# Conditional expert layer with gated mixing and a reaction-diffusion step

A Trainium2 kernel in raw Bass, and a series of changes to it. Each change is traced through the code, then its result is given.

The kernel sorts 128 samples by expert into 14 units of eight and 7 of four, runs each unit through its expert, and runs every sample through two shared experts. Two short passes on each sample's first row give the shared outputs that the gate reads; after the expert passes, 16 tiles of shared passes mix the outputs and apply the reaction and the two second differences. Weights land in `RW` or `EO` and are cut into a high part by the scalar engine and a low part by the vector engine or gpsimd, so that three products stand in for one fp32 product. Products go through four `ring` banks and four `acc` banks of PSUM. Each engine runs its own list of instructions, and counted semaphores alone order work between engines and transfers.

## The inputs

The reference program's inputs, by name, type and shape:

~~~text
x: float32 [128, 64, 256]
itok_B_0_2: int32 [128]
condB_zX: float32 [128]
condB_zY: float32 [128]
condB_zR: float32 [128]
L0_cond_wi: float32 [5, 256, 1024]
L0_cond_wo: float32 [5, 1024, 256]
L0_cond_swi: float32 [2, 256, 1024]
L0_cond_swo: float32 [2, 1024, 256]
L0_cond_g1: float32 [768, 256]
L0_cond_g2: float32 [256, 3]
~~~

## The kernel

This version passes the check below.

~~~python
from contextlib import ExitStack
import concourse.bass as bass
from concourse import mybir
F32 = mybir.dt.float32
F32R = mybir.dt.float32r
I32 = mybir.dt.int32
ALU = mybir.AluOpType
ACT = mybir.ActivationFunctionType
AX_X = mybir.AxisListType.X
NS, S, D, F, E = 128, 64, 256, 1024, 5
NC = F // 128
NBIG, NSMALL = 14, 7
NU = NBIG + NSMALL
NSLOT = 8 * NBIG + 4 * NSMALL
NT = NS // 8
RING = 4
NH = 4
LAG = 2
CUTS = {(0, 0): (0, 0), (0, 2): (0, 2), (0, 3): (0, 1), (0, 5): (0, 3), (0, 6): (1, 0), (0, 7): (1, 2),
        (1, 3): (1, 1), (1, 4): (2, 0), (1, 6): (2, 2), (1, 5): (1, 3)}
POOL_CUTS = {(0, 0), (0, 2)}
ROWS_AT = 3
class Count:
    def __init__(self, sem):
        self.sem = sem
        self.n = 0
    def up(self, k=1):
        self.n += k
        return self.n
def cond_resid_program(nc, x, itok, zx, zy, zr, wi, wo, swi, swo, g1, g2, out):
    eo_d = nc.dram_tensor("eo_scratch", (NS + NSLOT, S, D), F32, kind="Internal").ap()
    ctx = ExitStack()
    with ctx:
        def sb(name, shape, dt=F32, c=ctx):
            return c.enter_context(nc.sbuf_tensor(name, shape, dt))
        def sem(name):
            return Count(ctx.enter_context(nc.semaphore(name)))
        SWH = [sb(f"swh{i}", [128, 2, F], F32R) for i in range(2)]
        SWL = [sb(f"swl{i}", [128, 2, F], F32R) for i in range(2)]
        SWO = [sb(f"swo{i}", [128, NC, 2 * D], F32R) for i in range(2)]
        HH = sb("hh", [128, NH, 512], F32R)
        HL = sb("hl", [128, NH, 512], F32R)
        XH = [sb(f"xh{i}", [128, 2, 512], F32R) for i in range(2)]
        XL = [sb(f"xl{i}", [128, 2, 512], F32R) for i in range(2)]
        XF = sb("xf", [128, 2, 128])
        HF = sb("hf", [128, NH, 128])
        XS = [sb(f"xs{i}", [128, 4, D]) for i in range(2)]
        EO = [sb(f"eo{i}", [128, 4, D]) for i in range(2)]
        ident = sb("ident", [128, 128])
        ltri = sb("ltri", [128, 128])
        ones = sb("ones", [128, 128])
        rowi = sb("rowi", [128, NSLOT])
        b8 = sb("b8", [128, 128])
        outdef = sb("outdef", [1, NSLOT])
        pid = sb("pid", [128, 3], I32)
        pidf = sb("pidf", [128, 3])
        itk = sb("itk", [128, 1], I32)
        cols = sb("cols", [128, 3])
        tmp = sb("tmp", [128, 24])
        oneh = sb("oneh", [128, E])
        ci = sb("ci", [128, 3, E], I32)
        rows6 = sb("rows6", [128, 6, E])
        pick = sb("pick", [128, 5, E])
        picked = sb("picked", [128, 5])
        ranki = sb("ranki", [128, 2], I32)
        msel = sb("msel", [128, NSLOT])
        rowf = sb("rowf", [1, 2, NSLOT])
        tab = sb("tab", [1, 3, NSLOT], I32)
        S01 = sb("s01", [128, 2, D])
        gT = sb("gT", [128, 6, 128])
        g2s = sb("g2s", [128, 2, 3])
        sm = sb("sm", [128, 12])
        vals = sb("vals", [128, 6])
        WB = sb("wb", [128, 6, NT])
        NZ = sb("nz", [128, NT])
        C2 = sb("c2", [128, NT])
        with ExitStack() as early:
            EWH = [sb(f"ewh{i}", [128, 2, F], F32R, early) for i in range(2)]
            EWL = [sb(f"ewl{i}", [128, 2, F], F32R, early) for i in range(2)]
            EWO = [sb(f"ewo{i}", [128, NC, 2 * D], F32R, early) for i in range(2)]
            RW = [sb(f"rw{i}", [128, 1024], F32, early) for i in range(4)]
        EI = [sb(f"ei{i}", [128, 4, D]) for i in range(2)]
        Y = [sb(f"y{i}", [128, 6, D]) for i in range(2)]
        SS = sb("ss", [128, 4, D])
        QQ = sb("qq", [128, 4, D])
        OT = [sb(f"ot{i}", [128, 4, D]) for i in range(2)]
        g1s = sb("g1s", [128, 6, D])
        E0 = sb("e0", [128, D])
        z1 = sb("z1", [128, 2, 128])
        selb = sb("selb", [128, 128])
        wx = sb("wx", [128, 6, NT])
        mask16 = sb("mask16", [128, NT])
        ring = [ctx.enter_context(nc.psum_tensor(f"ring{i}", [128, 512], F32)) for i in range(RING)]
        acc = [ctx.enter_context(nc.psum_tensor(f"acc{i}", [128, 512], F32)) for i in range(4)]
        s_rp = sem("s_rp")
        s_ra = sem("s_ra")
        s_rf = sem("s_rf")
        s_h = sem("s_h")
        s_ap = sem("s_ap")
        s_aa = sem("s_aa")
        s_af = sem("s_af")
        s_ws = [[sem(f"s_ws{i}{p}") for p in range(4)] for i in range(2)]
        s_wx = [sem(f"s_wx{i}") for i in range(4)]
        s_wa = sem("s_wa")
        s_wd = sem("s_wd")
        s_wp = sem("s_wp")
        s_x = [sem(f"s_x{i}") for i in range(2)]
        s_st = [sem(f"s_st{i}") for i in range(2)]
        s_v = sem("s_v")
        s_q = sem("s_q")
        s_p = sem("s_p")
        s_it = sem("s_it")
        s_z = sem("s_z")
        s_g = sem("s_g")
        s_e0 = sem("s_e0")
        s_ei = [sem(f"s_ei{i}") for i in range(2)]
        s_hal = [sem(f"s_hal{i}") for i in range(2)]
        s_out = [sem(f"s_out{i}") for i in range(2)]
        pe, act, dve, sp, pool = [], [], [], [], []
        def wait(q, s, n):
            if n > 0:
                q.append(lambda e: e.wait_ge(s.sem, n))
        def vstep(fn, *waits):
            for s, n in waits:
                wait(dve, s, n)
            wait(dve, s_v, s_v.n)
            dve.append(lambda e: fn(e).then_inc(s_v.sem, 1))
            return s_v.up()
        def item_pe(fn, *waits):
            r = s_rp.n
            bank = ring[r % RING]
            wait(pe, s_rf, r - RING + 1)
            for s, n in waits:
                wait(pe, s, n)
            pe.append(lambda e: fn(e, bank).then_inc(s_rp.sem, 1))
            s_rp.up()
            return r
        def pool_step(fn):
            pool.append(lambda e: fn(e).then_inc(s_p.sem, 1))
            return s_p.up()
        v_pid = pool_step(lambda e: e.iota(pid[:, 0:1], [[1, 1]], base=0, channel_multiplier=1))
        pool_step(lambda e: e.memset(ones[:], 1.0))
        v_row = pool_step(lambda e: e.iota(rowi[:], [[1, NSLOT]], base=0, channel_multiplier=0,
                                           allow_small_or_imprecise_dtypes=True))
        wait(pool, s_p, s_p.n)
        v_ltri = pool_step(lambda e: e.affine_select(
            out=ltri[:], in_=ones[:], compare_op=ALU.is_ge, fill=0.0, base=-1,
            pattern=[[1, 128]], channel_multiplier=-1))
        v_ident = pool_step(lambda e: e.affine_select(
            out=ident[:], in_=ones[:], compare_op=ALU.is_equal, fill=0.0, base=0,
            pattern=[[-1, 128]], channel_multiplier=1))
        pool_step(lambda e: e.iota(b8[:], [[0, 16], [1, 8]], base=0, channel_multiplier=0,
                                   allow_small_or_imprecise_dtypes=True))
        v_const = pool_step(lambda e: e.iota(outdef[:], [[1, NSLOT]], base=NS, channel_multiplier=0,
                                             allow_small_or_imprecise_dtypes=True))
        def dma(q, s, to, of, *waits):
            for w, n in waits:
                wait(q, w, n)
            q.append(lambda e: e.dma_start(to, of).then_inc(s.sem, 16))
            return s.up(16)
        col = lambda a: a.rearrange("(p a) -> p a", a=1)
        dma(act, s_it, itk[:], col(itok))
        tile_x = {}
        tile_x[0] = dma(sp, s_x[0], XS[0][:, 0, :], x[:, 0, :])
        def perm_part1():
            T = lambda i: tmp[:, i:i + 1]
            vstep(lambda e: e.memset(cols[:, 1:2], 1.0))
            vstep(lambda e: e.memset(rows6[:, 3:5, 0:1], 0.0))
            vstep(lambda e: e.tensor_scalar(pid[:, 1:2], pid[:, 0:1], 7, None, ALU.bitwise_and), (s_p, v_pid))
            vstep(lambda e: e.tensor_scalar(pid[:, 2:3], pid[:, 0:1], 3, None, ALU.logical_shift_right))
            vstep(lambda e: e.tensor_copy(pidf[:], pid[:]))
            vstep(lambda e: e.tensor_copy(cols[:, 0:1], pidf[:, 0:1]))
            vstep(lambda e: e.tensor_copy(T(0), itk[:]), (s_it, 16))
            vstep(lambda e: e.tensor_scalar(T(1), T(0), 0.0, float(E), ALU.is_lt, ALU.mult))
            vstep(lambda e: e.tensor_tensor(T(2), T(0), T(1), ALU.add))
            vstep(lambda e: e.tensor_scalar(cols[:, 2:3], T(2), 0.0, float(E - 1), ALU.max, ALU.min))
            return vstep(lambda e: e.tensor_scalar(oneh[:], rowi[:, 0:E], cols[:, 2:3], None, ALU.is_equal),
                         (s_p, v_row))
        def perm_part2(r):
            bank = ring[r % RING]
            T = lambda i: tmp[:, i:i + 1]
            wait(dve, s_rp, r + 1)
            vstep(lambda e: e.tensor_copy(rows6[:, 5, :], bank[:, 0:E]))
            wait(dve, s_v, s_v.n)
            dve.append(lambda e: e.tensor_scalar(ci[:, 0, :], bank[:, E:2 * E], 3.0, None, ALU.add)
                       .then_inc(s_rf.sem, 1))
            s_rf.up()
            steps = []
            def later(fn, *waits):
                steps.append(lambda: vstep(fn, *waits))
            later(lambda e: e.tensor_scalar(ci[:, 1, :], ci[:, 0, :], 2, None, ALU.logical_shift_right),
                  (s_rf, s_rf.n))
            later(lambda e: e.tensor_scalar(ci[:, 2, :], ci[:, 0, :], 3, None, ALU.logical_shift_right))
            later(lambda e: e.tensor_copy(rows6[:, 0:2, :], ci[:, 1:3, :]))
            later(lambda e: e.scalar_tensor_tensor(rows6[:, 2, :], rows6[:, 1, :], -2.0, rows6[:, 0, :],
                                                   ALU.mult, ALU.add))
            for k in range(1, E):
                later(lambda e, k=k: e.tensor_tensor(rows6[:, 3:5, k:k + 1], rows6[:, 3:5, k - 1:k],
                                                     rows6[:, 1:3, k - 1:k], ALU.add))
            later(lambda e: e.tensor_tensor(T(3), rows6[:, 3, E - 1:E], rows6[:, 1, E - 1:E], ALU.add))
            later(lambda e: e.tensor_tensor(pick[:], rows6[:, 1:6, :],
                                            oneh[:].unsqueeze(1).to_broadcast([128, 5, E]), ALU.mult))
            later(lambda e: e.tensor_reduce(picked[:], pick[:], AX_X, ALU.add))
            pairs, before, odd, rank = (picked[:, a:a + 1] for a in (0, 2, 3, 4))
            later(lambda e: e.tensor_copy(ranki[:, 0:1], rank))
            later(lambda e: e.tensor_scalar(ranki[:, 1:2], ranki[:, 0:1], 2, None, ALU.logical_shift_right))
            later(lambda e: e.tensor_copy(T(4), ranki[:, 1:2]))
            later(lambda e: e.scalar_tensor_tensor(T(5), T(4), -4.0, rank, ALU.mult, ALU.add))
            later(lambda e: e.scalar_tensor_tensor(T(6), before, 2.0, T(4), ALU.mult, ALU.add))
            later(lambda e: e.scalar_tensor_tensor(T(7), T(3), 2.0, odd, ALU.mult, ALU.add))
            later(lambda e: e.tensor_tensor(T(8), T(6), T(7), ALU.subtract))
            later(lambda e: e.scalar_tensor_tensor(T(9), pairs, 2.0, T(4), ALU.mult, ALU.is_gt))
            later(lambda e: e.tensor_tensor(T(10), T(8), T(9), ALU.mult))
            later(lambda e: e.tensor_tensor(T(11), T(10), T(7), ALU.add))
            later(lambda e: e.scalar_tensor_tensor(T(12), T(11), 4.0, T(5), ALU.mult, ALU.add))
            later(lambda e: e.tensor_scalar(msel[:], rowi[:], T(12), None, ALU.is_equal))
            return steps
        def piece_src(a, b, p):
            if p < 2:
                return a[:, :, p * 512:(p + 1) * 512]
            return b[:, (p - 2) * 4:(p - 1) * 4, :]
        def wi_view(a):
            return a.rearrange("(k p) f -> p k f", p=128)
        def wo_view(b):
            return b.rearrange("(c p) d -> p c d", p=128)
        def raw(ws, p):
            flat = EO[p // 2][:].rearrange("q j d -> q (j d)") if (ws, p) in ((1, 0), (1, 2)) else RW[p][:]
            return flat.rearrange("q (k f) -> q k f", k=2) if p < 2 else \
                flat.rearrange("q (c d) -> q c d", c=4)
        def raw_free(ws, p):
            if ws == 0 or (ws, p) in ((1, 0), (1, 2)):
                return []
            old = ws - 2 if ws == 2 and p in (0, 2) else ws - 1
            waits = [cut[old, p]]
            if old < 2:
                g = 8 * old + (3 if p in (0, 2) else 7)
                waits.append((s_rp, item_of[g] + 1) if p < 2 else h_free[g])
            return waits
        def load_piece(ws, p, src):
            q = act if (ws, p) in ((1, 1), (1, 3)) else sp
            return dma(q, s_ws[ws][p], raw(ws, p), src, *raw_free(ws, p))
        cut = {}
        def cut_piece(ws, p, wt, free):
            wh, wl, woc = wt
            if p < 2:
                hi, lo = wh[:, :, p * 512:(p + 1) * 512], wl[:, :, p * 512:(p + 1) * 512]
            else:
                hi, lo = woc[:, (p - 2) * 4:(p - 1) * 4, 0:D], woc[:, (p - 2) * 4:(p - 1) * 4, D:2 * D]
            wait(act, *((s_ws[ws][p], 16) if ws < 2 else (s_wx[p], 16 * (ws - 1))))
            wait(act, s_ap, free)
            act.append(lambda e: e.activation(hi, raw(ws, p), ACT.Copy).then_inc(s_wa.sem, 1))
            q, s = (pool, s_wp) if (ws, p) in POOL_CUTS else (dve, s_wd)
            wait(q, s_wa, s_wa.up())
            q.append(lambda e: e.tensor_tensor(lo, raw(ws, p), hi.bitcast(F32), ALU.subtract).then_inc(s.sem, 1))
            cut[ws, p] = (s, s.up())
        xt_item = {}
        xt_free = {}
        def transpose_items(tile, kind):
            slot = tile % 2
            src = XS[slot]
            hi, lo = XH[slot], XL[slot]
            def item(blocks):
                def go(e, bank):
                    for k, j, c in blocks:
                        m = e.transpose(bank[:, c:c + 128], src[:, j, k * 128:(k + 1) * 128], ident[:])
                    return m
                def run():
                    r = item_pe(go, (s_x[slot], tile_x[tile]), (s_p, v_ident))
                    bank = ring[r % RING]
                    xt_item[tile] = r
                    if kind == "pre":
                        wait(dve, s_rp, r + 1)
                        dve.append(lambda e: e.tensor_copy(XF[:].rearrange("p k n -> p (k n)"), bank[:, 0:256])
                                   .then_inc(s_rf.sem, 1))
                        s_rf.up()
                        return
                    if kind == "big":
                        k = blocks[0][0]
                        h_, l_, ps = hi[:, k, :], lo[:, k, :], bank[:]
                    else:
                        h_, l_ = hi[:, :, 0:256], lo[:, :, 0:256]
                        ps = bank[:].rearrange("p (k n) -> p k n", k=2)
                    wait(act, s_rp, max(r + 1, xt_free.get(tile - 2, 0)))
                    act.append(lambda e: e.activation(h_, ps, ACT.Copy).then_inc(s_ra.sem, 1))
                    wait(dve, s_ra, s_ra.up())
                    dve.append(lambda e: e.tensor_tensor(l_, ps, h_.bitcast(F32), ALU.subtract)
                               .then_inc(s_rf.sem, 1))
                    s_rf.up()
                    assert s_rf.n == r + 1
                return run
            if kind == "big":
                return [item([(k, j, j * 128) for j in range(4)]) for k in range(2)]
            if kind == "small":
                return [item([(k, j, k * 256 + j * 128) for k in range(2) for j in range(2)])]
            return [item([(k, 0, k * 128) for k in range(2)])]
        passes = []
        passes.append(dict(kind="pre", tile=0, nb=1, n=128, w=(SWH[0], SWL[0], SWO[0]), ws=0, i=0))
        passes.append(dict(kind="pre", tile=0, nb=1, n=128, w=(SWH[1], SWL[1], SWO[1]), ws=1, i=1))
        for u in range(NU):
            big = u < NBIG
            passes.append(dict(kind="exp", tile=1 + u, nb=4 if big else 2, n=512 if big else 256,
                               w=(EWH[u % 2], EWL[u % 2], EWO[u % 2]), ws=2 + u, i=u))
        for t in range(NT):
            for b in range(2):
                passes.append(dict(kind="sh", tile=1 + NU + t, nb=4, n=512,
                                   w=(SWH[b], SWL[b], SWO[b]), ws=b, i=t, b=b))
        kind_of = {0: "pre"}
        for q in passes[2:]:
            kind_of[q["tile"]] = "small" if q["n"] == 256 else "big"
        chunks = [(n, c) for n in range(len(passes)) for c in range(NC)]
        item_of = {}
        bank_free = [0] * 4
        acc_up = {}
        h_free = {}
        st_val = {}
        y_free = {}
        def first_product(g):
            n, c = chunks[g]
            q = passes[n]
            wh, wl, _ = q["w"]
            xh, xl = XH[q["tile"] % 2], XL[q["tile"] % 2]
            w = q["n"]
            def go(e, bank):
                cs = slice(c * 128, (c + 1) * 128)
                for k in range(2):
                    e.matmul(bank[:, 0:w], wh[:, k, cs], xh[:, k, 0:w], start=(k == 0), stop=False)
                    e.matmul(bank[:, 0:w], wh[:, k, cs], xl[:, k, 0:w], start=False, stop=False)
                    m = e.matmul(bank[:, 0:w], wl[:, k, cs], xh[:, k, 0:w], start=False, stop=(k == 1))
                return m
            def plain(e, bank):
                rw = raw(n, c // 4)
                for k in range(2):
                    m = e.matmul(bank[:, 0:128], rw[:, k, c % 4 * 128:(c % 4 + 1) * 128], XF[:, k, :],
                                 start=(k == 0), stop=(k == 1))
                return m
            if q["kind"] == "pre":
                item_of[g] = item_pe(plain, (s_ws[n][c // 4], ws_up[n, c // 4]), (s_rf, xt_item[0] + 1))
                return
            r = item_pe(go, cut[q["ws"], c // 4], (s_rf, xt_item[q["tile"]] + 1))
            item_of[g] = r
            if c == NC - 1:
                xt_free[q["tile"]] = r + 1
        def take_h(g):
            n, c = chunks[g]
            q = passes[n]
            w = q["n"]
            r = item_of[g]
            bank = ring[r % RING]
            if q["kind"] == "pre":
                wait(dve, s_rp, r + 1)
                wait(dve, *h_free.get(g - NH, (s_h, 0)))
                dve.append(lambda e: e.tensor_scalar(HF[:, g % NH, :], bank[:, 0:128], 0.0, None, ALU.max)
                           .then_inc(s_rf.sem, 1))
                s_rf.up()
                return
            hh, hl = HH[:, g % NH, 0:w], HL[:, g % NH, 0:w]
            wait(act, s_rp, r + 1)
            wait(act, *h_free.get(g - NH, (s_h, 0)))
            act.append(lambda e: e.activation(hh, bank[:, 0:w], ACT.Relu).then_inc(s_ra.sem, 1))
            wait(dve, s_ra, s_ra.up())
            dve.append(lambda e: e.scalar_tensor_tensor(hl, bank[:, 0:w], 0.0, hh.bitcast(F32), ALU.max,
                                                        ALU.subtract).then_inc(s_rf.sem, 1))
            s_rf.up()
            assert s_rf.n == r + 1
        def second_product(g):
            n, c = chunks[g]
            q = passes[n]
            woc = q["w"][2]
            wait(pe, s_rf, item_of[g] + 1)
            pre = q["kind"] == "pre"
            wait(pe, *((s_ws[n][2 + c // 4], ws_up[n, 2 + c // 4]) if pre else cut[q["ws"], 2 + c // 4]))
            for j in range(q["nb"]):
                js = slice(j * 128, (j + 1) * 128)
                if c == 0:
                    wait(pe, s_af, bank_free[j])
                last = (c == NC - 1)
                def go(e, j=j, js=js, last=last):
                    if pre:
                        m = e.matmul(acc[0][:, 0:D], HF[:, g % NH, :], raw(n, 2 + c // 4)[:, c % 4, :],
                                     start=(c == 0), stop=last)
                        m.then_inc(s_ap.sem if last else s_h.sem, 1)
                        return
                    e.matmul(acc[j][:, 0:2 * D], HH[:, g % NH, js], woc[:, c, :], start=(c == 0), stop=False)
                    m = e.matmul(acc[j][:, D:2 * D], HL[:, g % NH, js], woc[:, c, 0:D], start=False, stop=last)
                    if last:
                        m.then_inc(s_ap.sem, 1)
                    elif j == q["nb"] - 1:
                        m.then_inc(s_h.sem, 1)
                pe.append(go)
                if last:
                    acc_up[n, j] = s_ap.up()
            h_free[g] = (s_ap, s_ap.n) if last else (s_h, s_h.up())
        def evacuate(n):
            q = passes[n]
            if q["kind"] == "pre":
                wait(dve, s_ap, acc_up[n, 0])
                dve.append(lambda e: e.tensor_copy(S01[:, q["i"], :], acc[0][:, 0:D]).then_inc(s_af.sem, 1))
                bank_free[0] = q["done"] = s_af.up()
                return
            for j in range(q["nb"]):
                if q["kind"] == "exp":
                    dst, scale = EO[q["i"] % 2][:, j, :], None
                    if j == 0 and q["i"] < 2:
                        wait(act, *cut[1, 2 * q["i"]])
                    if j == 0 and q["i"] >= 2:
                        wait(act, s_st[q["i"] % 2], st_val[q["i"] - 2])
                else:
                    dst, scale = EO[q["b"]][:, j, :], WB[:, 1 + q["b"], q["i"]:q["i"] + 1]
                    if j == 0:
                        if q["i"] == 0:
                            wait(act, s_st[q["b"]], s_st[q["b"]].n)
                            wait(act, s_rf, wb_item + 1)
                        else:
                            wait(act, s_v, u_free[q["i"] - 1, q["b"]])
                wait(act, s_ap, acc_up[n, j])
                if scale is None:
                    act.append(lambda e, j=j, dst=dst: e.activation(dst, acc[j][:, 0:D], ACT.Copy)
                               .then_inc(s_aa.sem, 1))
                else:
                    act.append(lambda e, j=j, dst=dst, scale=scale: e.activation(
                        dst, acc[j][:, 0:D], ACT.Copy, scale=scale).then_inc(s_aa.sem, 1))
                wait(dve, s_aa, s_aa.up())
                if scale is None:
                    dve.append(lambda e, j=j, dst=dst: e.tensor_tensor(dst, acc[j][:, D:2 * D], dst, ALU.add)
                               .then_inc(s_af.sem, 1))
                else:
                    dve.append(lambda e, j=j, dst=dst, scale=scale: e.scalar_tensor_tensor(
                        dst, acc[j][:, D:2 * D], scale, dst, ALU.mult, ALU.add).then_inc(s_af.sem, 1))
                bank_free[j] = s_af.up()
            q["done"] = s_af.n
        u_free = {}
        wb_item = None
        y_done = {}
        regs = {}
        def table_value(e, q, k, row, slot, hi):
            e.reg_load(regs[q][k], tab[0:1, row, slot:slot + 1])
            return e.snap(regs[q][k], min_val=0, max_val=hi)
        def slots_of(u):
            return (8 * u, 8) if u < NBIG else (8 * NBIG + 4 * (u - NBIG), 4)
        def load_unit_weights(u, which=(0, 2, 1, 3)):
            s0, _ = slots_of(u)
            def go(e):
                v = table_value(e, "pool", 0, 2, s0, E - 1)
                a = wi[bass.ds(v, 1), :, :].rearrange("a (k p) f -> p (a k) f", p=128)
                b = wo[bass.ds(v, 1), :, :].rearrange("a (c p) d -> p (a c) d", p=128)
                for p, waits in need:
                    for w, n in waits:
                        e.wait_ge(w.sem, n)
                    e.dma_start(raw(2 + u, p), piece_src(a, b, p)).then_inc(s_wx[p].sem, 16)
            need = [(p, raw_free(2 + u, p)) for p in which]
            for p in which:
                s_wx[p].up(16)
            pool.append(go)
        def load_unit_x(u):
            tile = 1 + u
            s0, k = slots_of(u)
            slot = tile % 2
            if tile >= 2:
                wait(sp, s_rp, xt_item[tile - 2] + 1)
            def go(e):
                for b in range(k):
                    v = table_value(e, "sp", b % 4, 0, s0 + b, NS - 1)
                    e.dma_start(XS[slot][b:128:k, 0:k // 2, :],
                                x[bass.ds(v, 1), :, :].rearrange("a (p j) d -> (a p) j d", p=128 // k)) \
                        .then_inc(s_x[slot].sem, 16)
            sp.append(go)
            tile_x[tile] = s_x[slot].up(16 * k)
        def store_unit(u):
            s0, k = slots_of(u)
            wait(sp, s_af, passes[2 + u]["done"])
            def go(e):
                for b in range(k):
                    v = table_value(e, "sp", b % 4, 1, s0 + b, NS + NSLOT - 1)
                    e.dma_start(eo_d[bass.ds(v, 1), :, :].rearrange("a (p j) d -> (a p) j d", p=128 // k),
                                EO[u % 2][b:128:k, 0:k // 2, :]).then_inc(s_st[u % 2].sem, 16)
            sp.append(go)
            st_val[u] = s_st[u % 2].up(16 * k)
        def load_tile_x(t):
            tile = 1 + NU + t
            waits = [(s_rp, xt_item[tile - 2] + 1)]
            if t >= 2:
                waits.append((s_v, y_free[t - 2]))
            tile_x[tile] = dma(sp, s_x[tile % 2], XS[tile % 2][:].rearrange("p j d -> p (j d)"),
                               x[8 * t:8 * t + 8, :, :].rearrange("b (p j) d -> p b (j d)", j=4), *waits)
        ei_val = {}
        def load_tile_eo(t):
            waits = [(s_v, y_free[t - 2])] if t >= 2 else []
            ei_val[t] = dma(sp, s_ei[t % 2], EI[t % 2][:].rearrange("p j d -> p (j d)"),
                            eo_d[8 * t:8 * t + 8, :, :].rearrange("b (p j) d -> p b (j d)", j=4), *waits)
        def gate_transposes(dst0, srcs, *waits):
            def go(e, bank):
                for a, src in enumerate(srcs):
                    m = e.transpose(bank[:, a * 128:(a + 1) * 128], src, ident[:])
                return m
            r = item_pe(go, *waits)
            bank = ring[r % RING]
            n = len(srcs)
            wait(dve, s_rp, r + 1)
            dve.append(lambda e: e.tensor_copy(gT[:, dst0:dst0 + n, :].rearrange("p a n -> p (a n)"),
                                               bank[:, 0:n * 128]).then_inc(s_rf.sem, 1))
            s_rf.up()
        def gate_hidden():
            def go(e, bank):
                for m in range(2):
                    for k in range(6):
                        i = e.matmul(bank[:, m * 128:(m + 1) * 128], g1s[:, k, m * 128:(m + 1) * 128],
                                     gT[:, k, :], start=(k == 0), stop=(k == 5))
                return i
            r = item_pe(go, (s_rf, s_rf.n), (s_g, 32))
            bank = ring[r % RING]
            wait(dve, s_rp, r + 1)
            dve.append(lambda e: e.tensor_scalar(z1[:].rearrange("p a n -> p (a n)"), bank[:, 0:256], 0.0,
                                                 None, ALU.max).then_inc(s_rf.sem, 1))
            s_rf.up()
        def gate_softmax():
            def go(e, bank):
                for m in range(2):
                    i = e.matmul(bank[:, 0:3], z1[:, m, :], g2s[:, m, :], start=(m == 0), stop=(m == 1))
                return i
            r = item_pe(go, (s_rf, s_rf.n))
            bank = ring[r % RING]
            wait(dve, s_rp, r + 1)
            wait(dve, s_v, s_v.n)
            dve.append(lambda e: e.tensor_copy(sm[:, 0:3], bank[:, 0:3]).then_inc(s_rf.sem, 1))
            s_rf.up()
            vstep(lambda e: e.tensor_reduce(sm[:, 3:4], sm[:, 0:3], AX_X, ALU.max), (s_rf, s_rf.n))
            v = vstep(lambda e: e.tensor_scalar(sm[:, 4:5], sm[:, 3:4], -1.0, None, ALU.mult))
            wait(act, s_v, v)
            act.append(lambda e: e.activation(sm[:, 5:8], sm[:, 0:3], ACT.Exp, bias=sm[:, 4:5])
                       .then_inc(s_q.sem, 1))
            vstep(lambda e: e.tensor_reduce(sm[:, 8:9], sm[:, 5:8], AX_X, ALU.add), (s_q, s_q.up()))
            vstep(lambda e: e.reciprocal(sm[:, 9:10], sm[:, 8:9]))
            vstep(lambda e: e.tensor_scalar(vals[:, 0:3], sm[:, 5:8], sm[:, 9:10], None, ALU.mult))
            for a in range(3):
                v = vstep(lambda e, a=a: e.tensor_scalar(wx[:, a, :], mask16[:], vals[:, a:a + 1], None, ALU.mult))
            return v
        def gate_masks():
            vstep(lambda e: e.tensor_scalar(mask16[:], rowi[:, 0:NT], pidf[:, 2:3], None, ALU.is_equal))
            vstep(lambda e: e.tensor_scalar(selb[:], b8[:], pidf[:, 1:2], None, ALU.is_equal))
            for a in range(3, 6):
                vstep(lambda e, a=a: e.tensor_scalar(wx[:, a, :], mask16[:], vals[:, a:a + 1], None, ALU.mult),
                      (s_z, 48))
        def gate_spread(v):
            r = item_pe(lambda e, bank: e.matmul(bank[:, 0:6 * NT], selb[:],
                                                 wx[:].rearrange("p a t -> p (a t)"), start=True, stop=True),
                        (s_v, v))
            bank = ring[r % RING]
            wait(dve, s_rp, r + 1)
            dve.append(lambda e: e.tensor_copy(WB[:].rearrange("p a t -> p (a t)"), bank[:, 0:6 * NT])
                       .then_inc(s_rf.sem, 1))
            s_rf.up()
            vstep(lambda e: e.tensor_scalar(NZ[:], WB[:, 5, :], -1.0, None, ALU.mult), (s_rf, s_rf.n))
            vstep(lambda e: e.tensor_tensor(C2[:], WB[:, 3, :], WB[:, 4, :], ALU.add))
            vstep(lambda e: e.tensor_scalar(C2[:], C2[:], -2.0, 1.0, ALU.mult, ALU.add))
            vstep(lambda e: e.tensor_tensor(C2[:], C2[:], WB[:, 5, :], ALU.add))
            return r
        def inner(t):
            return Y[t % 2][:, 1:5, :]
        def residual(t):
            tile = 1 + NU + t
            sc = WB[:, 0, t:t + 1]
            y_free[t] = vstep(lambda e: e.scalar_tensor_tensor(
                inner(t), EI[t % 2][:], sc, XS[tile % 2][:], ALU.mult, ALU.add),
                (s_ei[t % 2], ei_val[t]), (s_x[tile % 2], tile_x[tile]))
        def add_u(t, b):
            v = vstep(lambda e: e.tensor_tensor(inner(t), inner(t), EO[b][:], ALU.add), (s_af, s_af.n))
            u_free[t, b] = v
            y_done[t] = v
        hal = {}
        def halos(t):
            y = Y[t % 2]
            dma(sp, s_hal[t % 2], y[8:128, 0, :], y[0:120, 4, :], (s_v, y_done[t]))
            dma(sp, s_hal[t % 2], y[0:120, 5, :], y[8:128, 1, :])
            dma(sp, s_hal[t % 2], y[0:8, 0, :], y[0:8, 2, :])
            hal[t] = dma(sp, s_hal[t % 2], y[120:128, 5, :], y[120:128, 3, :])
        def lap_x(t):
            y = inner(t)
            vstep(lambda e: e.tensor_tensor(SS[:, :, 1:D - 1], y[:, :, 0:D - 2], y[:, :, 2:D], ALU.add))
            vstep(lambda e: e.tensor_scalar(SS[:, :, 0:D:D - 1], y[:, :, 1:D:D - 3], 2.0, None, ALU.mult))
            wait(act, s_v, y_done[t])
            if t >= 1:
                wait(act, s_v, q_free[t - 1])
            act.append(lambda e: e.activation(QQ[:], y, ACT.Identity, scale=NZ[:, t:t + 1],
                                              bias=C2[:, t:t + 1]).then_inc(s_q.sem, 1))
            q_val[t] = s_q.up()
        q_val, q_free, out_val, o_done = {}, {}, {}, {}
        def react(t):
            vstep(lambda e: e.tensor_tensor(QQ[:], QQ[:], inner(t), ALU.mult), (s_q, q_val[t]))
        def add_x(t):
            vstep(lambda e: e.scalar_tensor_tensor(QQ[:], SS[:], WB[:, 3, t:t + 1], QQ[:], ALU.mult, ALU.add))
        def lap_y(t):
            y = Y[t % 2]
            vstep(lambda e: e.tensor_tensor(SS[:], y[:, 0:4, :], y[:, 2:6, :], ALU.add),
                  (s_hal[t % 2], hal[t]))
        def finish(t):
            ot = OT[t % 2]
            waits = [(s_out[t % 2], out_val[t - 2])] if t >= 2 else []
            v = vstep(lambda e: e.scalar_tensor_tensor(ot[:], SS[:], WB[:, 4, t:t + 1], QQ[:], ALU.mult, ALU.add),
                      *waits)
            q_free[t] = v
            o_done[t] = v
        def store_tile(t):
            out_val[t] = dma(sp, s_out[t % 2], out[8 * t:8 * t + 8, :, :].rearrange("b (p j) d -> p b (j d)", j=4),
                             OT[t % 2][:].rearrange("p j d -> p (j d)"), (s_v, o_done[t]))
        first = len(passes) - 2 * NT
        ws_up = {}
        def load_shared(i, p):
            ws_up[i, p] = load_piece(i, p, piece_src(wi_view(swi[i]), wo_view(swo[i]), p))
        for i, p in ((0, 0), (0, 2), (0, 1), (0, 3), (1, 0), (1, 2)):
            load_shared(i, p)
        v_oneh = perm_part1()
        def counts(e, bank):
            e.matmul(bank[:, 0:E], ltri[:], oneh[:], start=True, stop=True)
            return e.matmul(bank[:, E:2 * E], ones[:], oneh[:], start=True, stop=True)
        def rows(e, bank):
            e.matmul(bank[0:1, 0:NSLOT], cols[:, 0:1], msel[:], start=True, stop=True)
            e.matmul(bank[0:1, NSLOT:2 * NSLOT], cols[:, 1:2], msel[:], start=True, stop=True)
            return e.matmul(bank[0:1, 2 * NSLOT:3 * NSLOT], cols[:, 2:3], msel[:], start=True, stop=True)
        r = item_pe(counts, (s_v, v_oneh), (s_p, v_ltri))
        steps = perm_part2(r)
        def some(k):
            for _ in range(min(k, len(steps))):
                steps.pop(0)()
        for run in transpose_items(0, "pre"):
            run()
        some(4)
        gate_v = None
        G = len(chunks)
        for g in range(G + LAG):
            n, c = chunks[g] if g < G else (len(passes), g - G)
            q = passes[n] if n < len(passes) else dict(kind="end", i=NT)
            if n == 0 and c == ROWS_AT:
                assert not steps
                r = item_pe(rows, (s_v, s_v.n))
                bank = ring[r % RING]
                vstep(lambda e, bank=bank: e.tensor_copy(rowf[:].rearrange("p a n -> p (a n)"),
                                                         bank[0:1, 0:2 * NSLOT]), (s_rp, r + 1))
                dve.append(lambda e, bank=bank: e.tensor_copy(tab[:, 2, :], bank[0:1, 2 * NSLOT:3 * NSLOT])
                           .then_inc(s_rf.sem, 1))
                s_rf.up()
                vstep(lambda e: e.tensor_copy(tab[:, 0, :], rowf[:, 0, :]))
                for eng in (sp, pool):
                    wait(eng, s_rf, s_rf.n)
                    wait(eng, s_v, s_v.n)
                vstep(lambda e: e.scalar_tensor_tensor(rowf[:, 1, :], rowf[:, 1, :], 0.5, outdef[:],
                                                       ALU.is_lt, ALU.mult), (s_p, v_const))
                tab_v = vstep(lambda e: e.tensor_tensor(tab[:, 1, :], rowf[:, 0, :], rowf[:, 1, :], ALU.add))
                load_unit_x(0)
                load_unit_x(1)
                for a, z in enumerate((zx, zy, zr)):
                    dma(sp, s_z, vals[:, 3 + a:4 + a], col(z))
                dma(sp, s_g, g2s[:], g2.rearrange("(k p) d -> p k d", p=128))
                wait(sp, s_v, tab_v)
            last_tile = 1 + NU + NT - 1
            if q["kind"] != "end" and not (q["kind"] == "pre" and q["i"] == 0) and \
                    not (q["kind"] == "sh" and q["b"] == 0) and q["tile"] < last_tile:
                if c == 4:
                    todo = transpose_items(q["tile"] + 1, kind_of[q["tile"] + 1])
                    todo.pop(0)()
                elif c == 5 and todo:
                    todo.pop(0)()
            if n == 2 and c == 4:
                gate_transposes(2, [S01[:, a, k * 128:(k + 1) * 128] for a in range(2) for k in range(2)],
                                (s_af, passes[1]["done"]))
            if n == first:
                if c == 3:
                    gate_masks()
                if c == 6:
                    gate_transposes(0, [E0[:, k * 128:(k + 1) * 128] for k in range(2)], (s_e0, 16))
                if c == 7:
                    gate_hidden()
            if n == first + 1 and c == 0:
                gate_v = gate_softmax()
            if n == first + 1 and c == 1:
                wb_item = gate_spread(gate_v)
            if g < G:
                first_product(g)
                take_h(g)
                if n == 0:
                    some(7)
            if g >= LAG:
                second_product(g - LAG)
                if chunks[g - LAG][1] == NC - 1:
                    evacuate(chunks[g - LAG][0])
            if (n, c) in CUTS:
                ws, p = CUTS[n, c]
                cut_piece(ws, p, passes[ws]["w"], 0)
            if n == 0 and c == NC - 1:
                load_shared(1, 1)
                load_unit_weights(0, (0, 2))
            if n == 1 and c == 1:
                load_shared(1, 3)
            if 1 <= n < 1 + NU:
                u = n - 1
                when = {2: 0, 3: 2, 5: 1, 6: 3} if u else {}
                if c in when:
                    free = acc_up[u, passes[u]["nb"] - 1] if u >= 2 else 0
                    cut_piece(2 + u, when[c], passes[n + 1]["w"], free)
            if 2 <= n < 2 + NU:
                u = n - 2
                if c == 0:
                    if u + 2 < NU:
                        load_unit_x(u + 2)
                    elif u + 2 == NU:
                        load_tile_x(0)
                if c == 2 and u >= 1:
                    store_unit(u - 1)
                if c == 7 and u + 2 < NU:
                    load_unit_weights(u + 2)
            if n == first and c == 2:
                store_unit(NU - 1)
                for a in range(2):
                    wait(sp, s_st[a], s_st[a].n)
                dma(sp, s_e0, E0[:], eo_d[0:NS, 0, :])
                dma(sp, s_g, g1s[:], g1.rearrange("(k p) d -> p k d", p=128))
                load_tile_eo(0)
            if n == 2 and c == 1:
                load_unit_weights(0, (1, 3))
                cut_piece(2, 1, passes[2]["w"], 0)
            if n == 2 and c == 2:
                cut_piece(2, 3, passes[2]["w"], 0)
                load_unit_weights(1)
            if q["kind"] in ("sh", "end"):
                t = q["i"]
                if q["kind"] == "sh" and q["b"] == 1:
                    if c == 2:
                        residual(t)
                    if c == 3:
                        add_u(t, 0)
                elif t >= 1 and q["kind"] == "sh":
                    if c == 1:
                        add_u(t - 1, 1)
                        halos(t - 1)
                    if c == 2:
                        lap_x(t - 1)
                    if c == 3:
                        react(t - 1)
                    if c == 4:
                        add_x(t - 1)
                    if c == 5:
                        lap_y(t - 1)
                    if c == 6:
                        finish(t - 1)
                        store_tile(t - 1)
                if q["kind"] == "sh" and q["b"] == 0 and c == 3 and t + 1 < NT:
                    load_tile_x(t + 1)
                    load_tile_eo(t + 1)
        t = NT - 1
        add_u(t, 1)
        halos(t)
        lap_x(t)
        react(t)
        add_x(t)
        lap_y(t)
        finish(t)
        store_tile(t)
        for a in range(2):
            wait(sp, s_out[a], s_out[a].n)
        block = ctx.enter_context(nc.Block())
        @block.sync
        def _(e):
            regs["sp"] = [e.alloc_register(f"sample{k}") for k in range(4)]
            for f in sp:
                f(e)
        @block.tensor
        def _(e):
            for f in pe:
                f(e)
        @block.scalar
        def _(e):
            for f in act:
                f(e)
        @block.vector
        def _(e):
            for f in dve:
                f(e)
        @block.gpsimd
        def _(e):
            regs["pool"] = [e.alloc_register("expert")]
            for f in pool:
                f(e)
_INS = ["x", "itok_B_0_2", "condB_zX", "condB_zY", "condB_zR", "L0_cond_wi", "L0_cond_wo", "L0_cond_swi",
        "L0_cond_swo", "L0_cond_g1", "L0_cond_g2"]
def kernel(**inputs):
    import numpy as np
    import concourse.bacc as bacc
    from concourse.bass_utils import run_bass_kernel_spmd
    nc = bacc.Bacc("TRN2", target_bir_lowering=False, num_devices=1)
    arrays, args = {}, []
    for name in _INS:
        a = np.ascontiguousarray(inputs[name])
        arrays[f"in_{name}"] = a
        args.append(nc.dram_tensor(f"in_{name}", a.shape, mybir.dt.from_np(a.dtype), kind="ExternalInput").ap())
    args.append(nc.dram_tensor("out_0", (NS, S, D), F32, kind="ExternalOutput").ap())
    cond_resid_program(nc, *args)
    r = run_bass_kernel_spmd(nc, [arrays], core_ids=[0])
    return r.results[0]["out_0"]
~~~

## The check

Each version is built for the chip and then run in the instruction-level simulator with its race detector on. The run must end, and the outputs must be finite and agree with the reference within bounds. A version can fail by a data race (a PSUM bank conflict among them), a semaphore race, a deadlock, NaN or inf, wrong values, a read of memory that it has not written, or a refusal by the build. The simulator fills memory that was never written with NaN and refuses most reads of bytes that still belong to an earlier tile.

## Change 1, to the kernel above

~~~diff
--- before.py
+++ after.py
@@ -457,13 +457,19 @@
             slot = tile % 2
             if tile >= 2:
                 wait(sp, s_rp, xt_item[tile - 2] + 1)
-            def go(e):
-                for b in range(k):
-                    v = table_value(e, "sp", b % 4, 0, s0 + b, NS - 1)
-                    e.dma_start(XS[slot][b:128:k, 0:k // 2, :],
-                                x[bass.ds(v, 1), :, :].rearrange("a (p j) d -> (a p) j d", p=128 // k)) \
-                        .then_inc(s_x[slot].sem, 16)
-            sp.append(go)
+            def go(name, these):
+                def run(e):
+                    for b in these:
+                        v = table_value(e, name, b % 4, 0, s0 + b, NS - 1)
+                        e.dma_start(XS[slot][b:128:k, 0:k // 2, :],
+                                    x[bass.ds(v, 1), :, :].rearrange("a (p j) d -> (a p) j d", p=128 // k)) \
+                            .then_inc(s_x[slot].sem, 16)
+                return run
+            if u == 0:
+                sp.append(go("sp", range(4)))
+                act.append(go("act", range(4, 8)))
+            else:
+                sp.append(go("sp", range(k)))
             tile_x[tile] = s_x[slot].up(16 * k)
         def store_unit(u):
             s0, k = slots_of(u)
@@ -639,7 +645,7 @@
                            .then_inc(s_rf.sem, 1))
                 s_rf.up()
                 vstep(lambda e: e.tensor_copy(tab[:, 0, :], rowf[:, 0, :]))
-                for eng in (sp, pool):
+                for eng in (sp, act, pool):
                     wait(eng, s_rf, s_rf.n)
                     wait(eng, s_v, s_v.n)
                 vstep(lambda e: e.scalar_tensor_tensor(rowf[:, 1, :], rowf[:, 1, :], 0.5, outdef[:],
@@ -768,6 +774,7 @@
                 f(e)
         @block.scalar
         def _(e):
+            regs["act"] = [e.alloc_register(f"early{k}") for k in range(4)]
             for f in act:
                 f(e)
         @block.vector
~~~

The change has the scalar queue issue four of the eight sample loads of unit 0 into `XS[1]`, with registers of its own and the waits on `s_rf` and `s_v` that sync and gpsimd have. Two things are to be checked: whether those waits cover the write of `tab[:, 0, :]` before the scalar queue's `reg_load`, and whether `s_x[1]` reaches `tile_x[1]` only when all eight transfers have landed.

The loop `for eng in (sp, act, pool):` appends its two waits to the scalar list before `load_unit_x(0)` appends `go("act", range(4, 8))`. At that point `s_v.n` is 37, the count of `tensor_copy(tab[:, 0, :], rowf[:, 0, :])`, and each `vstep` waits for the one before it. The scalar `reg_load` therefore follows the write of row 0; the later write goes to `tab[:, 1, :]`. The vector engine needs from the scalar queue only the `itok` load at its head to get there, since cuts (0, 0) and (0, 2) subtract on gpsimd.

The two ranges name eight values of `b`, and `b:128:k` gives each its own 16 partitions. `s_x[1]` starts at 0 and `tile_x[1]` is 8 * 16 = 128. The Trainium skill's "DMA: Bandwidth & Descriptors" says that only the full 16 shows that a transfer has landed, so 128 needs all eight. Unit 2, the next to add to `s_x[1]`, waits for `xt_item[1] + 1`, after tile 1's transposes.

Verdict: it passes the check.

Result: the version passed the check.

## Change 2, to the kernel above

~~~diff
--- before.py
+++ after.py
@@ -54,6 +54,7 @@
         outdef = sb("outdef", [1, NSLOT])
         pid = sb("pid", [128, 3], I32)
         pidf = sb("pidf", [128, 3])
+        mask16 = sb("mask16", [128, NT])
         itk = sb("itk", [128, 1], I32)
         cols = sb("cols", [128, 3])
         tmp = sb("tmp", [128, 24])
@@ -71,6 +72,7 @@
         g2s = sb("g2s", [128, 2, 3])
         sm = sb("sm", [128, 12])
         vals = sb("vals", [128, 6])
+        wx = sb("wx", [128, 6, NT])
         WB = sb("wb", [128, 6, NT])
         NZ = sb("nz", [128, NT])
         C2 = sb("c2", [128, NT])
@@ -88,8 +90,6 @@
         E0 = sb("e0", [128, D])
         z1 = sb("z1", [128, 2, 128])
         selb = sb("selb", [128, 128])
-        wx = sb("wx", [128, 6, NT])
-        mask16 = sb("mask16", [128, NT])
         ring = [ctx.enter_context(nc.psum_tensor(f"ring{i}", [128, 512], F32)) for i in range(RING)]
         acc = [ctx.enter_context(nc.psum_tensor(f"acc{i}", [128, 512], F32)) for i in range(4)]
         s_rp = sem("s_rp")
@@ -237,8 +237,7 @@
                 waits.append((s_rp, item_of[g] + 1) if p < 2 else h_free[g])
             return waits
         def load_piece(ws, p, src):
-            q = act if (ws, p) in ((1, 1), (1, 3)) else sp
-            return dma(q, s_ws[ws][p], raw(ws, p), src, *raw_free(ws, p))
+            return dma(sp, s_ws[ws][p], raw(ws, p), src, *raw_free(ws, p))
         cut = {}
         def cut_piece(ws, p, wt, free):
             wh, wl, woc = wt
~~~

The change allocates `mask16` and `wx` ahead of the `early` tensors instead of last, and issues every `load_piece` transfer from the sync queue. Two things are to be checked: whether the SBUF still holds the lasting tensors and the `early` block together, and whether the waits from `raw_free`, now on the sync queue, can all be met without work queued behind them there.

`mask16` takes 64 bytes per partition and `wx` 384, and both now stand in front of `with ExitStack() as early:`, not in the bytes that the block gives back. The Trainium skill's "SBUF — State Buffer" gives 224 KiB per partition less 16 KiB for DMA descriptors, which is 212,992 bytes. With each tensor padded to 32 bytes, `SWH` through `EO` take 117,760 and `ident` through `C2` take 13,440. `EWH`, `EWL` and `EWO` add 65,536, and `RW[0]` to `RW[2]` add 12,288. The sum is 209,024, which leaves at most 3,968 bytes. `RW[3]`, `[128, 1024]` in F32, needs 4,096, so its allocation fails.

On the sync queue, piece (1, 1) waits for `s_wd` 1 and `s_rp` 11, and piece (1, 3) for `s_wd` 2 and `s_ap` 1. Cuts and products of pass 0 give these counts, and the loads they need stand in front on that queue, so no circle forms. The lists are filled only after the allocations, and the build stops at `RW[3]`.

Verdict: the build refuses it.

Result: the version was refused by the build.

~~~text
AssertionError: ran out of SBUF while allocating tensor rw3 (dt.float32[128, 1024]); need 4096B, have 3808B (base=225536, top=229344)
  line 794, in kernel: cond_resid_program(nc, *args)
  line 83, in cond_resid_program: RW = [sb(f"rw{i}", [128, 1024], F32, early) for i in range(4)]
  line 35, in sb: return c.enter_context(nc.sbuf_tensor(name, shape, dt))
~~~

## Change 3, on top of change 1

~~~diff
--- before.py
+++ after.py
@@ -17,7 +17,7 @@
 NH = 4
 LAG = 2
 CUTS = {(0, 0): (0, 0), (0, 2): (0, 2), (0, 3): (0, 1), (0, 5): (0, 3), (0, 6): (1, 0), (0, 7): (1, 2),
-        (1, 3): (1, 1), (1, 4): (2, 0), (1, 6): (2, 2), (1, 5): (1, 3)}
+        (1, 2): (1, 1), (1, 3): (1, 3), (1, 5): (2, 0), (1, 6): (2, 2)}
 POOL_CUTS = {(0, 0), (0, 2)}
 ROWS_AT = 3
 class Count:
~~~

The change moves the cuts of pieces (1, 1), (1, 3) and (2, 0) to other chunks of pass 1 through `CUTS`, leaving (2, 2) where it was. Two things are to be checked: whether each moved cut's load can complete without work queued behind that cut on the scalar or vector engine, and whether every `cut` entry is recorded before `raw_free`, `evacuate` or a product looks it up.

Sync loads six pieces at the start; the scalar queue issues piece (1, 1) at (0, 7) and piece (1, 3) at (1, 1). Their cuts now stand at (1, 2) and (1, 3), behind both loads. Load (1, 1) waits for `s_wd` 1, from the cut at (0, 3), and `s_rp` 11, chunk 7's product. Load (1, 3) waits for `s_wd` 2, from the cut at (0, 5), and `s_ap` 1, the last second product of pass 0. Those products read `XF`, `HF` and raw pieces, and the last vector work they need is `take_h(7)`, ahead of both cuts. Piece (2, 0) is loaded by gpsimd at (0, 7) after `s_wp` 1 and chunk 3's product; its cut is now at (1, 5). No load needs work behind its cut.

`raw_free(2, 1)` and `raw_free(2, 3)` look up `cut[1, 1]` and `cut[1, 3]` at (2, 1). `cut[2, 0]` is first used by the product at (2, 0). `evacuate` reads `cut[1, 0]` and `cut[1, 2]`, recorded in pass 0. Every entry is recorded earlier.

Verdict: it passes the check.

Result: the version passed the check.

## Change 4, on top of change 3

~~~diff
--- before.py
+++ after.py
@@ -645,7 +645,7 @@
                            .then_inc(s_rf.sem, 1))
                 s_rf.up()
                 vstep(lambda e: e.tensor_copy(tab[:, 0, :], rowf[:, 0, :]))
-                for eng in (sp, act, pool):
+                for eng in (sp, pool):
                     wait(eng, s_rf, s_rf.n)
                     wait(eng, s_v, s_v.n)
                 vstep(lambda e: e.scalar_tensor_tensor(rowf[:, 1, :], rowf[:, 1, :], 0.5, outdef[:],
~~~

The change takes the scalar engine out of the loop that waits on `s_rf` and `s_v` after the table is written, leaving sync and gpsimd. Two things are to be checked: whether the eight transfers split over two queues bring `s_x[1]` to the count that tile 1's transposes wait for, and whether the scalar queue's `reg_load` from `tab` is ordered after the write of `tab[:, 0, :]`.

Sync still runs `go("sp", range(4))` and the scalar queue `go("act", range(4, 8))`. Each transfer adds 16 to `s_x[1]`, which starts at 0, and `tile_x[1]` is 128, so the eight transfers together make exactly the count that tile 1's transposes wait for.

The scalar queue's first `table_value` reads `tab[0:1, 0, 4:5]`. In front of it stand only the `itok` load and the copies of cuts (0, 0) and (0, 2), which wait for `s_ws[0][0]` and `s_ws[0][2]`. No wait on `s_v` or `s_rf` is left there. The writer of row 0 is `vstep` number 37 on the vector engine. Chunk 0's product waits for the same first load; after it the vector engine still has three `take_h` steps, 19 chained steps up to `msel`, the `rows` product to wait for and the copy into `rowf`. Nothing holds the scalar queue through that chain. It gets past its two copies and loads a register from row 0 of `tab` before anything has written it; on a chip the sample index would be stale.

Verdict: it reads memory that it has not written, or goes out of bounds.

Result: the version read memory that it had not written, or went out of bounds.

~~~text
RuntimeError: Attempt to read data for sbuf tensor tab (id: 43) accessed memory that's uninitialized
~~~

## Change 5, to the kernel above

~~~diff
--- before.py
+++ after.py
@@ -71,6 +71,7 @@
         g2s = sb("g2s", [128, 2, 3])
         sm = sb("sm", [128, 12])
         vals = sb("vals", [128, 6])
+        wx = sb("wx", [128, 6, NT])
         WB = sb("wb", [128, 6, NT])
         NZ = sb("nz", [128, NT])
         C2 = sb("c2", [128, NT])
@@ -237,8 +238,7 @@
                 waits.append((s_rp, item_of[g] + 1) if p < 2 else h_free[g])
             return waits
         def load_piece(ws, p, src):
-            q = act if (ws, p) in ((1, 1), (1, 3)) else sp
-            return dma(q, s_ws[ws][p], raw(ws, p), src, *raw_free(ws, p))
+            return dma(sp, s_ws[ws][p], raw(ws, p), src, *raw_free(ws, p))
         cut = {}
         def cut_piece(ws, p, wt, free):
             wh, wl, woc = wt
~~~

The change adds an allocation of `wx` before `WB` while keeping the later one, and issues every `load_piece` transfer from the sync queue. Two things are to be checked: whether two allocations named `wx` can both be made and fit in SBUF beside the `early` block, and whether the sync queue can meet the `raw_free` waits of pieces (1, 1) and (1, 3) in its order.

The added line allocates `wx`, 6 * 16 * 4 = 384 bytes per partition, in front of `WB`, so it is held while the `early` block is open. By the Trainium skill's "SBUF — State Buffer", 224 KiB less 16 KiB of descriptor scratch leaves 212,992 bytes. With padding to 32 bytes, `SWH` through `EO` take 117,760 and `ident` through `C2`, with `wx`, take 13,376. `EWH`, `EWL`, `EWO` and `RW[0]` to `RW[2]` add 77,824, for a sum of 208,960. At most 4,032 bytes remain, and `RW[3]` needs 1024 * 4 = 4,096, so the list that makes `RW` fails on its last tensor. The second `sb("wx", ...)` repeats the name but stands behind the `early` block and is never reached.

The sync queue would wait for `s_wd` 1 and `s_rp` 11 for piece (1, 1), then `s_wd` 2 and `s_ap` 1 for piece (1, 3). All come from pass 0's cuts and products, and the loads these need are issued earlier on that queue. The order holds, but no list is filled before the build stops.

Verdict: the build refuses it.

Result: the version was refused by the build.

~~~text
AssertionError: ran out of SBUF while allocating tensor rw3 (dt.float32[128, 1024]); need 4096B, have 3872B (base=225472, top=229344)
  line 795, in kernel: cond_resid_program(nc, *args)
  line 82, in cond_resid_program: RW = [sb(f"rw{i}", [128, 1024], F32, early) for i in range(4)]
  line 35, in sb: return c.enter_context(nc.sbuf_tensor(name, shape, dt))
~~~

## Change 6, to the kernel above

~~~diff
--- before.py
+++ after.py
@@ -237,8 +237,7 @@
                 waits.append((s_rp, item_of[g] + 1) if p < 2 else h_free[g])
             return waits
         def load_piece(ws, p, src):
-            q = act if (ws, p) in ((1, 1), (1, 3)) else sp
-            return dma(q, s_ws[ws][p], raw(ws, p), src, *raw_free(ws, p))
+            return dma(sp, s_ws[ws][p], raw(ws, p), src, *raw_free(ws, p))
         cut = {}
         def cut_piece(ws, p, wt, free):
             wh, wl, woc = wt
~~~

The change issues the loads of pieces (1, 1) and (1, 3) from the sync queue instead of the scalar queue. Two things are to be checked: whether the `raw_free` waits alone order these loads after every read of the old contents of `RW[1]` and `RW[3]`, and whether the sync queue can meet those waits without work that needs a transfer queued behind them.

`RW[1]` holds piece (0, 1). Its readers are the scalar copy and vector subtract of the cut, and the products of chunks 4 to 7. `raw_free(1, 1)` waits for `s_wd` 1, the subtract, which itself waits on `s_wa` for the copy, and for `s_rp` 11, chunk 7's product; matmuls complete in program order, so chunks 4 to 6 are covered. `RW[3]` is read by cut (0, 3) and the second products of chunks 4 to 7. `raw_free(1, 3)` waits for `s_wd` 2 and `h_free[7]`, which is `s_ap` 1 on the last of them. No read rests on the scalar queue's order.

On sync the two loads follow the six first weight loads, the sample loads of units 0 and 1 and the wait for `tab_v`. The counts need pieces (0, 0) to (0, 3) and, since chunk 9's product precedes chunk 7's second product, piece (1, 0). All are issued in front. Behind the two loads comes `load_unit_x(2)`, whose samples are for tile 3. Neither wait depends on it.

Verdict: it passes the check.

Result: the version passed the check.

## Change 7, to the kernel above

~~~diff
--- before.py
+++ after.py
@@ -17,7 +17,7 @@
 NH = 4
 LAG = 2
 CUTS = {(0, 0): (0, 0), (0, 2): (0, 2), (0, 3): (0, 1), (0, 5): (0, 3), (0, 6): (1, 0), (0, 7): (1, 2),
-        (1, 3): (1, 1), (1, 4): (2, 0), (1, 6): (2, 2), (1, 5): (1, 3)}
+        (1, 2): (1, 1), (1, 3): (1, 3), (1, 5): (2, 0), (1, 6): (2, 2)}
 POOL_CUTS = {(0, 0), (0, 2)}
 ROWS_AT = 3
 class Count:
@@ -639,7 +639,7 @@
                            .then_inc(s_rf.sem, 1))
                 s_rf.up()
                 vstep(lambda e: e.tensor_copy(tab[:, 0, :], rowf[:, 0, :]))
-                for eng in (sp, pool):
+                for eng in (sp, act, pool):
                     wait(eng, s_rf, s_rf.n)
                     wait(eng, s_v, s_v.n)
                 vstep(lambda e: e.scalar_tensor_tensor(rowf[:, 1, :], rowf[:, 1, :], 0.5, outdef[:],
@@ -768,6 +768,7 @@
                 f(e)
         @block.scalar
         def _(e):
+            regs["act"] = [e.alloc_register(f"early{k}") for k in range(4)]
             for f in act:
                 f(e)
         @block.vector
~~~

The change moves the cuts of pieces (1, 1), (1, 3) and (2, 0) within pass 1, makes the scalar engine wait on `s_rf` and `s_v` after the table is written, and allocates it four registers. Two things are to be checked: whether the vector engine reaches those counts without scalar work queued behind the waits, and whether each moved cut's load can complete before that cut blocks its engines.

Where the loop `for eng in (sp, act, pool):` runs, `s_rf.n` is 6 and `s_v.n` is 37. The vector work up to these counts is the permutation steps, the copy into `XF`, three `take_h` calls and the table copies. It needs from the scalar queue only the `itok` load at its head: a "pre" `take_h` runs on the vector engine alone, and cuts (0, 0) and (0, 2) subtract on gpsimd. The copy of cut (0, 1), the first that the vector engine waits for, stands behind the waits, and its subtract stands behind the steps that give these counts on the vector queue. No circle forms, and no list entry uses `regs["act"]`.

Loads (1, 1) and (1, 3) stand on the scalar queue at (0, 7) and (1, 1), ahead of their cuts at (1, 2) and (1, 3). They wait for `s_wd` 1 and `s_rp` 11, then `s_wd` 2 and `s_ap` 1, all given by pass 0 work whose last vector step is `take_h(7)`. Piece (2, 0), loaded by gpsimd at (0, 7), needs `s_wp` 1 and chunk 3's product; its cut is at (1, 5). Each load can land.

Verdict: it passes the check.

Result: the version passed the check.
